# A change to a kernel

A Trainium2 kernel in Tile for eight cores. Each change is traced through the code before it is run; then its result is given, and at the end why.

## The inputs

From the reference program:

~~~python
kernel_name = 'mk_macaron_d1_jaxref_r8_3f96a9'
~~~

The reference program's inputs, by name, type and shape, before any split over the cores:

~~~text
L0_attn_x: bfloat16 [2, 1024, 128]
L0_attn_W_in: bfloat16 [128, 128]
L0_attn_W_k: bfloat16 [256, 128]
L0_attn_W_v: bfloat16 [256, 128]
L0_attn_W_q: bfloat16 [256, 128]
L0_attn_W_beta: bfloat16 [256, 128]
L0_attn_b_beta: bfloat16 [8, 32]
L0_attn_W_out: bfloat16 [128, 256]
L0_ffn_centroids: bfloat16 [64, 128]
L0_ffn_expert_biases: bfloat16 [64]
L0_ffn_Ws_up: bfloat16 [128, 64]
L0_ffn_Ws_down: bfloat16 [64, 128]
L0_ffn_W_up: bfloat16 [64, 128, 64]
L0_ffn_W_down: bfloat16 [64, 64, 128]
~~~

## The kernel

This version passes the check below.

~~~python
import contextlib
from concourse import mybir
import concourse.bass as bass
from concourse.masks import make_identity
F32 = mybir.dt.float32
BF = mybir.dt.bfloat16
AF = mybir.ActivationFunctionType
OP = mybir.AluOpType
AX = mybir.AxisListType
D = 128
E = 64
NP = E // 2
TOK = 256
HALO = 64
GS = 16
W = HALO - GS
DECAY = 0.85
L = 32
C = TOK // L
T = TOK + HALO
NS = W + L
SEAM = 1.5 * 2.0 ** -7
def input_shard_spec():
    return {}
class Ctx:
    pass
def load_consts(g):
    nc, cp = g.nc, g.cp
    ins = g.ins
    g.eps = cp.tile([128, 1], F32, name="eps")
    nc.vector.memset(g.eps[:], 1e-5)
    g.junk = cp.tile([128, 1], F32, name="junk")
    g.identf = cp.tile([128, 128], F32, name="identf")
    make_identity(nc, g.identf[:])
    g.ident = cp.tile([128, 128], BF, name="ident")
    nc.vector.tensor_copy(g.ident[:], g.identf[:])
    preload(g, AF.Sqrt, g.eps)
def preload(g, func, after):
    g.nc.scalar.activation(g.junk[:1], after[:1, :1], func, scale=0.0)
def load_weights(g):
    nc, cp, ins = g.nc, g.cp, g.ins
    g.wup = cp.tile([128, E, 64], BF, name="wup")
    g.wdn = cp.tile([128, 2, NP // 2, D], BF, name="wdn")
    g.cent = cp.tile([64, D], BF, name="cent")
    g.brep = cp.tile([128, E], BF, name="brep")
    g.wsup = cp.tile([128, 128], BF, name="wsup")
    g.wsdn = cp.tile([128, D], BF, name="wsdn")
    def up(eng, lo, hi):
        eng.dma_start(out=g.wup[:, lo:hi, :], in_=ins["L0_ffn_W_up"][lo:hi, :, :].rearrange("e d f -> d e f"))
    def down(eng, a, lo, hi):
        src = ins["L0_ffn_W_down"][32 * a:32 * a + 32, :, :].rearrange("e (i r) d -> (e i) r d", i=4)
        eng.dma_start(out=g.wdn[:, a, lo:hi, :], in_=src[:, lo:hi, :])
    nc.gpsimd.memset(g.wsup[:, 64:], 0.0)
    nc.gpsimd.memset(g.wsdn[64:], 0.0)
    nc.scalar.dma_start(out=g.cent[:], in_=ins["L0_ffn_centroids"][:, :])
    nc.scalar.dma_start(out=g.brep[:], in_=ins["L0_ffn_expert_biases"][:].unsqueeze(0).to_broadcast([128, E]))
    nc.scalar.dma_start(out=g.wsup[:, :64], in_=ins["L0_ffn_Ws_up"][:, :])
    up(nc.scalar, 0, 8)
    nc.gpsimd.dma_start(out=g.wsdn[:64], in_=ins["L0_ffn_Ws_down"][:, :])
    up(nc.sync, 8, 20)
    up(nc.sync, 20, 32)
    for r in (0, 8):
        down(nc.sync, 0, r, r + 8)
    up(nc.sync, 32, 48)
    up(nc.sync, 48, 64)
    for r in (0, 8):
        down(nc.sync, 1, r, r + 8)
def load_attention_weights(g):
    nc, cp, ins = g.nc, g.cp, g.ins
    g.wnat = {}
    for n, ch in (("W_in", 1), ("W_k", 2), ("W_q", 2), ("W_v", 2), ("W_beta", 2)):
        t = cp.tile([128, ch, D], BF, name="nat_" + n)
        nc.sync.dma_start(out=t[:], in_=ins["L0_attn_" + n][:, :].rearrange("(c p) d -> p c d", p=128))
        g.wnat[n] = t
    g.wonat = cp.tile([128, 256], BF, name="nat_wo")
    nc.sync.dma_start(out=g.wonat[:], in_=ins["L0_attn_W_out"][:, :])
    g.bb = cp.tile([1, 256], BF, name="bb")
    nc.sync.dma_start(out=g.bb[:], in_=ins["L0_attn_b_beta"][:, :].rearrange("h n -> (h n)").unsqueeze(0))
def build_consts(g):
    nc, cp = g.nc, g.cp
    t = g.irep0 = cp.tile([128, 32], F32, name="irep0")
    nc.vector.tensor_reduce(t[:], g.identf[:].rearrange("p (u i) -> p i u", u=4), axis=AX.X, op=OP.add)
    g.irep = cp.tile([128, 4, 32], BF, name="irep")
    nc.vector.tensor_copy(g.irep[:], t[:].unsqueeze(1).to_broadcast([128, 4, 32]))
def build_masks(g):
    nc, cp = g.nc, g.cp
    t2 = cp.tile([128, 4], F32, name="cmask0")
    nc.vector.tensor_reduce(t2[:], g.identf[:].rearrange("p (a c x) -> p c a x", a=4, c=4), axis=AX.XY, op=OP.add)
    g.cmask = cp.tile([128, 4, 32], BF, name="cmask")
    nc.vector.tensor_copy(g.cmask[:], t2[:].unsqueeze(2).to_broadcast([128, 4, 32]))
def build_key_masks(g):
    nc, cp = g.nc, g.cp
    g.ksc = cp.tile([128, 1], F32, name="ksc")
    nc.vector.tensor_reduce(g.ksc[:], g.identf[:].rearrange("p (b x) -> p b x", x=8)[:, :, 0:4], axis=AX.XY, op=OP.add,
                            negate=True)
    g.kmask = cp.tile([128, 4, 32], BF, name="kmask")
    nc.vector.tensor_scalar(g.kmask[:], g.cmask[:], g.ksc[:], None, op0=OP.mult)
def build_rest(g):
    nc, cp = g.nc, g.cp
    g.bones = cp.tile([128, 128], BF, name="bones")
    nc.gpsimd.memset(g.bones[:], 0.0)
    for u in range(4):
        nc.gpsimd.memset(g.bones[32 * u:32 * u + 32, 32 * u:32 * u + 32], 1.0)
    g.bonesf = cp.tile([128, 128], F32, name="bonesf")
    nc.gpsimd.tensor_copy(g.bonesf[:], g.bones[:])
    g.onesf = cp.tile([128, 128], F32, name="onesf")
    nc.gpsimd.memset(g.onesf[:], 1.0)
    g.ones = cp.tile([1, 128], BF, name="ones")
    nc.gpsimd.memset(g.ones[:], 1.0)
    hmt = cp.tile([128, 8], F32, name="hmt")
    nc.gpsimd.memset(hmt[:], 1.0)
    nc.gpsimd.memset(hmt[:, 0:8:4], 0.0)
    g.hm = cp.tile([128, 1], F32, name="hm")
    pv = nc.gpsimd.partition_id()
    nc.gpsimd.tensor_copy(g.hm[:], hmt[:, bass.ds(pv, 1)])
    rk = cp.tile([128, 32], F32, name="rk")
    for i in range(32):
        nc.gpsimd.memset(rk[:, i:i + 1], -DECAY ** (GS - 1 - i) if i < GS else 0.0)
    nc.gpsimd.tensor_tensor(rk[:], rk[:], g.irep0[:], op=OP.mult)
    g.rk = rk
def build_weights(g):
    g.gw = g.cp.tile([128, 1], F32, name="gw")
    g.nc.vector.tensor_reduce(g.gw[:], g.rk[:], axis=AX.X, op=OP.add)
def alloc_scan(g):
    nc, cp = g.nc, g.cp
    NB, G = T // L, C // 2
    def zeroed(shape, name, eng):
        t = cp.tile(shape, BF, name=name)
        dims = "abcde"[:len(shape) - 1]
        eng.memset(t[:].rearrange("p %s -> p (%s)" % (" ".join(dims), " ".join(dims))).bitcast(F32), 0.0)
        return t
    g.KQ = zeroed([128, L, NB, 2, 8], "KQ", nc.gpsimd)
    g.VT = zeroed([128, L, NB, 2, 8], "VT", nc.gpsimd)
    g.DR = [[zeroed([128, 128], "DR%d_%d" % (q, k), nc.gpsimd) for k in range(3)] for q in range(G)]
    g.DH = [zeroed([128, L + 1, 128], "DH%d" % q, nc.gpsimd) for q in range(G)]
    g.xstart = [cp.tile([128, 128], BF, name="xst%d" % q) for q in range(G)]
    g.xend = [cp.tile([128, 128], BF, name="xen%d" % q) for q in range(G)]
def transpose_weight(g, bank, n):
    src = g.wnat[n]
    ch = src.shape[1]
    t = g.wT[n] = g.cp.tile([128, ch * 128], BF, name="T_" + n)
    p = bank(BF)
    for c in range(ch):
        g.nc.tensor.transpose(p[:, c * 128:c * 128 + 128], src[:, c, :], g.ident[:])
    yield 1
    g.nc.vector.tensor_copy(t[:], p[:, :ch * 128])
def transpose_w_out(g, bank):
    nc, cp = g.nc, g.cp
    wrep = cp.tile([128, 4, 2, 2, 32], BF, name="wrep")
    g.worep = cp.tile([128, 4, D], BF, name="worep")
    for c in range(2):
        yield 1
        nc.vector.tensor_copy(wrep[:, :, c], g.wonat[:].rearrange("p (h u i) -> p u h i", h=2, u=4))
        yield 1
    for h in range(0, 4, 2):
        p = bank(BF)
        for k in range(2):
            nc.tensor.transpose(p[:, k * 128:k * 128 + 128], wrep[:, h + k].rearrange("p c h i -> p (c h i)"), g.ident[:])
        yield 1
        nc.vector.tensor_copy(g.worep[:, h:h + 2, :].rearrange("p h d -> p (h d)"), p[:, :256])
        yield 1
def later(fn, *args):
    yield 1
    fn(*args)
def ln_stats(g, sb, xt, sizes):
    nc = g.nc
    k = len(sizes)
    mv = sb.tile([128, k, 2], F32, name="ln_mv", tag="ln_mv", bufs=1)
    rs = sb.tile([128, k], F32, name="ln_rs", tag="ln_rs", bufs=1)
    if min(sizes) < 128:
        nc.vector.memset(mv[:], 1.0)
    sts = [sb.tile([128, 6], F32, name="ln_st") for _ in sizes]
    for i, n in enumerate(sizes):
        nc.vector.bn_stats(sts[i][:n], xt[i][:n])
    for i, n in enumerate(sizes):
        nc.vector.bn_aggr(mv[:n, i, :], sts[i][:n])
    nc.scalar.activation(rs[:], mv[:, :, 1], AF.Sqrt, bias=g.eps[:])
    preload(g, AF.Silu, rs)
    ri = sb.tile([128, k], F32, name="ln_ri", tag="ln_ri", bufs=1)
    nc.vector.reciprocal(ri[:], rs[:])
    return mv, ri
def layernorm(g, sb, xt, sizes, outs):
    mv, ri = ln_stats(g, sb, xt, sizes)
    for i, n in enumerate(sizes):
        g.nc.vector.tensor_scalar(outs[i][:n], xt[i][:n], mv[:n, i, 0:1], ri[:n, i:i + 1], op0=OP.subtract, op1=OP.mult)
def ffn(g, src, dst, sizes, tagp, then=None, mid={}, ph_bufs=2, ahead=4, warm=0, ordered=False):
    nc, tc = g.nc, g.tc
    offs = [sum(sizes[:i]) for i in range(len(sizes))]
    tiles = list(enumerate(sizes))
    TT = sum(sizes)
    wide = len(sizes) > 2
    with tc.sbuf_pool(name=tagp + "sb", bufs=1) as sb1, tc.sbuf_pool(name=tagp + "wk", bufs=3) as sb, \
            tc.psum_pool(name=tagp + "py", bufs=1) as py, tc.psum_pool(name=tagp + "pw", bufs=1) as pw, \
            tc.psum_pool(name=tagp + "ph", bufs=ph_bufs) as p1, \
            contextlib.nullcontext() if ordered else tc.manual_schedule(engines={
                mybir.EngineType.PE, mybir.EngineType.DVE, mybir.EngineType.Activation}):
        def bank(dt=F32):
            return pw.tile([128, 512 if dt == F32 else 1024], dt, name="wb", tag="wb", bufs=3)
        if wide:
            yT = py.tile([128, TT], F32, name="yT")
        else:
            ys = [py.tile([128, D], F32, name="y%d" % i) for i in range(len(sizes))]
        def junk(n):
            for _ in range(n):
                nc.tensor.matmul((yT if wide else ys[0])[:, :128], lhsT=g.ident[:], rhs=g.ident[:], start=True, stop=True)
        xdt, idt = (BF, g.ident) if wide else (F32, g.identf)
        xT = sb1.tile([128, TT], F32, name="xT")
        xnT = sb1.tile([128, TT], BF, name="xnT")
        cwT = sb1.tile([128, 2, TT], BF, name="cwT")
        s2 = sb1.tile([128, len(sizes)], F32, name="s2")
        nc.vector.memset(s2[:], 1.0)
        pt = bank(xdt)
        for i, n in tiles:
            nc.tensor.transpose(pt[:, offs[i]:offs[i] + n], src[i][:n], idt[:n, :n])
        nc.scalar.copy(xT[:], pt[:, :TT])
        junk(warm)
        pa = bank()
        for i, n in tiles:
            nc.tensor.matmul(pa[:n, E * i:E * i + E], lhsT=xT[:, offs[i]:offs[i] + n], rhs=g.centT[:], start=True, stop=True)
        mv, ri = ln_stats(g, sb, src, sizes)
        xns = [sb1.tile([128, D], BF, name="xn%d" % i) for i in range(len(sizes))]
        for i, n in tiles:
            nc.vector.tensor_scalar(xns[i][:n], src[i][:n], mv[:n, i, 0:1], ri[:n, i:i + 1], op0=OP.subtract, op1=OP.mult)
        hri = sb1.tile([128, len(sizes)], F32, name="hri")
        nc.vector.tensor_scalar(hri[:], ri[:], 0.5, None, op0=OP.mult)
        pt = bank(BF)
        for i, n in tiles:
            nc.tensor.transpose(pt[:, offs[i]:offs[i] + n], xns[i][:n], g.ident[:n, :n])
        nc.scalar.copy(xnT[:], pt[:, :TT])
        bis, ths = [], []
        for i, n in tiles:
            bi = sb.tile([128, E], F32, name="bi")
            nc.vector.scalar_tensor_tensor(bi[:n], pa[:n, E * i:E * i + E], ri[:n, i:i + 1], g.brep[:n], op0=OP.mult, op1=OP.add)
            bis.append(bi)
        for i, n in tiles:
            th = sb.tile([128, E], F32, name="th")
            nc.scalar.activation(th[:n], pa[:n, E * i:E * i + E], AF.Tanh, scale=hri[:n, i:i + 1])
            ths.append(th)
        m8s, rps, mks, w2s = ([sb.tile([128, k], F32, name=nm) for _ in sizes]
                              for nm, k in (("m8", 8), ("rp", E), ("mk", E), ("w2", E)))
        for i, n in tiles:
            nc.vector.max(m8s[i][:n], bis[i][:n])
        for i, n in tiles:
            nc.vector.match_replace(out=rps[i][:n], in_to_replace=m8s[i][:n], in_values=bis[i][:n], imm_value=-3.0e38)
        for i, n in tiles:
            nc.vector.tensor_tensor(mks[i][:n], rps[i][:n], bis[i][:n], op=OP.not_equal)
        for i, n in tiles:
            nc.vector.scalar_tensor_tensor(w2s[i][:n], ths[i][:n], 1.0, mks[i][:n], op0=OP.add, op1=OP.mult, accum_out=s2[:n, i:i + 1])
        r2 = sb.tile([128, len(sizes)], F32, name="r2", bufs=1)
        nc.vector.tensor_scalar(r2[:], s2[:], 2e-8, None, op0=OP.add)
        nc.vector.reciprocal(r2[:], r2[:])
        def expert_weights(a, wait=False):
            cws = []
            if wait:
                yield 1
            for i, n in tiles:
                cw = sb.tile([128, 32, 4], BF, name="cw")
                nc.vector.tensor_scalar(cw[:n], w2s[i][:n, 32 * a:32 * a + 32].unsqueeze(2).to_broadcast([n, 32, 4]),
                                        r2[:n, i:i + 1], None, op0=OP.mult)
                cws.append(cw)
            yield 1
            pc = bank(BF)
            for i, n in tiles:
                nc.tensor.transpose(pc[:, offs[i]:offs[i] + n], cws[i][:n].rearrange("p e i -> p (e i)"), g.ident[:n, :n])
            yield 1
            nc.vector.tensor_copy(cwT[:, a, :], pc[:, :TT])
        def down(w, hw, start, stop):
            if wide:
                nc.tensor.matmul(yT[:], lhsT=w, rhs=hw, start=start, stop=stop)
            else:
                for i, n in tiles:
                    nc.tensor.matmul(ys[i][:n], lhsT=hw[:, offs[i]:offs[i] + n], rhs=w, start=start, stop=stop)
        groups = list(range(-2, NP, 2))
        hs = {}
        def first(p):
            ph = p1.tile([128, 2, 512 if wide else TT], F32, name="ph", tag="ph")
            k = 1 if p < 0 else 2
            for c in range(k):
                a, r = divmod(p + c, NP // 2)
                w = g.wsup[:] if p < 0 else g.wup[:, 32 * a:32 * a + 32, :].rearrange("d e (i r) -> d (e i) r", i=4)[:, :, r]
                nc.tensor.matmul(ph[:, c, :TT], lhsT=w, rhs=xnT[:], start=True, stop=True)
            h = hs[p] = sb1.tile([128, k, TT], BF, name="h%d" % p)
            nc.scalar.activation(h[:], ph[:, :k, :TT], AF.Silu)
        def second(p):
            if p < 0:
                down(g.wsdn[:], hs[p][:, 0], True, False)
                return
            a, r = divmod(p, NP // 2)
            hw = sb.tile([128, 2, TT], BF, name="hw")
            nc.vector.tensor_tensor(hw[:], hs[p][:], cwT[:, a, :].unsqueeze(1).to_broadcast([128, 2, TT]), op=OP.mult)
            for c in range(2):
                down(g.wdn[:, a, r + c, :], hw[:, c], False, p + c == NP - 1)
        side = []
        for k in range(len(groups) + ahead):
            if k in mid:
                side.append(mid[k](bank))
            if k == ahead + 2:
                side.append(expert_weights(1, True))
            if k < len(groups):
                first(groups[k])
            if k == ahead - 1:
                for _ in expert_weights(0):
                    pass
            side = [x for x in side if next(x, None) is not None]
            if k >= ahead:
                second(groups[k - ahead])
            side = [x for x in side if next(x, None) is not None]
        if then:
            preload(g, then, hs[groups[-1]][:, 0])
        if wide:
            ysb = sb1.tile([128, TT], F32, name="ysb")
            nc.vector.tensor_copy(ysb[:], yT[:])
            ys = [bank()[:, :D] for _ in sizes]
            for i, n in tiles:
                nc.tensor.transpose(ys[i][:n], ysb[:, offs[i]:offs[i] + n], g.identf[:])
        for i, n in tiles:
            nc.vector.scalar_tensor_tensor(dst[i][:n], ys[i][:n], 0.5, src[i][:n], op0=OP.mult, op1=OP.add)
def warm_up(g, bank, n):
    for _ in range(n):
        g.nc.tensor.matmul(bank[:], lhsT=g.ident[:], rhs=g.wup[:, 0:8, :].rearrange("p e f -> p (e f)"), start=True, stop=True)
def attention(g, xt, sizes):
    nc, tc = g.nc, g.tc
    offs = [sum(sizes[:i]) for i in range(len(sizes))]
    NB = T // L
    G = C // 2
    with tc.sbuf_pool(name="at", bufs=1) as a1, tc.sbuf_pool(name="atw", bufs=2) as aw:
        KQ, VT, DH, DR = g.KQ, g.VT, g.DH, g.DR
        brep = a1.tile([128, L, NB, 64], BF, name="betarep")
        KN2 = a1.tile([128, NS, 128], BF, name="KN2")
        xnT = a1.tile([128, T], BF, name="axnT")
        xpT = a1.tile([128, 1 + T + L - 1], BF, name="axpT")
        xps = a1.tile([128, L, NB], BF, name="axps")
        nc.gpsimd.memset(xpT[:], 0.0)
        xp = xpT[:, 1:1 + T]
        bd = nc.dram_tensor("beta_d", [4, T, 64], BF)
        AHEAD = 8
        def window(t, s):
            b, r = divmod(s, L)
            return t[:, r, b:b + C, :, :].rearrange("p c h x -> p (c h x)")
        with tc.psum_pool(name="ap0", bufs=8) as p0:
            def bank(dt=F32):
                return p0.tile([128, 512 if dt == F32 else 1024], dt, name="bk", tag="bk")
            xns = [aw.tile([128, D], BF, name="axn%d" % i, bufs=1) for i in range(len(sizes))]
            mv, ri = ln_stats(g, aw, xt, sizes)
            for i, n in enumerate(sizes):
                (nc.gpsimd if i == 2 else nc.vector).tensor_scalar(xns[i][:n], xt[i][:n], mv[:n, i, 0:1], ri[:n, i:i + 1],
                                                                   op0=OP.subtract, op1=OP.mult)
            px = bank()
            for i, n in enumerate(sizes):
                o = offs[i]
                pt = bank(BF)
                nc.tensor.transpose(pt[:, :n], xns[i][:n], g.ident[:n, :n])
                (nc.scalar.copy if i == 2 else nc.vector.tensor_copy)(xnT[:, o:o + n] if i == 0 else xnT[:, HALO + i - 1:T:2], pt[:, :n])
            nc.tensor.matmul(px[:, :T], lhsT=g.wT["W_in"][:], rhs=xnT[:], start=True, stop=True)
            nc.scalar.activation(xp[:, :HALO], px[:, :HALO], AF.Silu, scale=g.hm[:])
            nc.scalar.activation(xp[:, HALO:], px[:, HALO:T], AF.Silu)
            nc.vector.tensor_copy(xps[:].rearrange("p s b -> p b s"), xpT[:, 1 + GS:1 + GS + T].rearrange("p (b s) -> p b s", s=L))
            cs = [slice(hh * 128, hh * 128 + 128) for hh in range(2)]
            ss = aw.tile([128, 3, 8], F32, name="ss", bufs=1)
            nc.gpsimd.memset(ss[:], 1.0)
            order = tc.manual_schedule(engines={mybir.EngineType.PE, mybir.EngineType.DVE, mybir.EngineType.Activation,
                                                mybir.EngineType.Pool})
            order.__enter__()
            pk = [bank() for _ in sizes]
            kt = [aw.tile([128, 256], BF, name="kt%d" % i, bufs=1) for i in range(len(sizes))]
            for i, n in enumerate(sizes):
                nc.tensor.matmul(pk[i][:n, :256], lhsT=xp[:, offs[i]:offs[i] + n], rhs=g.wT["W_k"][:], start=True, stop=True)
                sq = aw.tile([128, 256], F32, name="sq", bufs=3)
                nc.scalar.activation(sq[:n], pk[i][:n, :256], AF.Square)
                nc.vector.tensor_reduce(ss[:n, i, :], sq[:n].rearrange("p (h j) -> p h j", h=8), axis=AX.X, op=OP.add)
            def blocks(dst, src, eng, us=range(4)):
                for u in us:
                    r = slice(32 * u, 32 * u + 32)
                    eng(dst(u)[r].rearrange("p s b -> p b s"), src[r].rearrange("p (b s) -> p b s", s=L))
            act, dve, pool = nc.scalar.copy, nc.vector.tensor_copy, nc.gpsimd.tensor_copy
            xf = xps[:].rearrange("p s b -> p (s b)")
            pbs = []
            for o in range(0, T, 128):
                n = min(128, T - o)
                pb = bank()
                nc.tensor.matmul(pb[:n, :256], lhsT=g.ones[:, :n], rhs=g.bb[:], start=True, stop=False)
                nc.tensor.matmul(pb[:n, :256], lhsT=xf[:, o:o + n], rhs=g.wT["W_beta"][:], start=False, stop=True)
                pbs.append((o, n, pb))
            def beta(o, n, pb):
                tb = aw.tile([128, 256], F32, name="tb", bufs=3)
                nc.scalar.activation(tb[:n], pb[:n, :256], AF.Tanh, scale=0.5)
                bt = aw.tile([128, 4, 2, 32], BF, name="bt", bufs=3)
                nc.vector.tensor_scalar(bt[:n].rearrange("p u h i -> p h u i"), tb[:n].rearrange("p (h u i) -> p h u i", h=2, u=4),
                                        0.5, 0.5, op0=OP.mult, op1=OP.add)
                nc.sync.dma_start(out=bd[:, o:o + n, :].rearrange("u t x -> t u x"), in_=bt[:n].rearrange("p u h i -> p u (h i)"))
                bl = brep[:].rearrange("p s b x -> p (s b) x")
                for lo, hi in ((0, 10), (10, 40), (40, 128)) if o == 0 else ((o, o + n),):
                    src = bd[:, lo:hi, :].rearrange("u t x -> u (t x)").unsqueeze(1).to_broadcast([4, 32, (hi - lo) * 64])
                    nc.sync.dma_start(out=bl[:, lo:hi, :].rearrange("p t x -> p (t x)"), in_=src)
            beta(*pbs[0])
            rn = aw.tile([128, 3, 8], F32, name="rn", bufs=1)
            preload(g, AF.Sqrt, sq)
            nc.scalar.activation(rn[:], ss[:], AF.Sqrt)
            preload(g, AF.Silu, rn[:, 0])
            pvs = []
            for hh in range(2):
                pv = bank()
                nc.tensor.matmul(pv[:, :T], lhsT=g.wT["W_v"][:, cs[hh]], rhs=xpT[:, 1 + GS:1 + GS + T], start=True, stop=True)
                pvs.append(pv[:, :T])
            def v_blocks(hh, eng, us):
                blocks(lambda u: VT[:, :, :, hh, u], pvs[hh], eng, us)
            vs = aw.tile([128, T], BF, name="vs", bufs=1)
            nc.vector.tensor_copy(vs[:], pvs[0])
            blocks(lambda u: VT[:, :, :, 0, u], vs[:], pool)
            v_blocks(1, dve, (0,))
            ra = aw.tile([128, 3, 8], F32, name="ra", bufs=1)
            nc.vector.tensor_scalar(ra[:], rn[:], -1.0, -1e-6, op0=OP.mult, op1=OP.add)
            nc.vector.reciprocal(ra[:], ra[:])
            for i, n in enumerate(sizes):
                nc.vector.tensor_tensor(kt[i][:n].rearrange("p (h j) -> p h j", h=8), pk[i][:n, :256].rearrange("p (h j) -> p h j", h=8),
                                        ra[:n, i, :].unsqueeze(2).to_broadcast([n, 8, 32]), op=OP.mult)
            for k in (1, 2):
                beta(*pbs[k])
            v_blocks(1, act, (2, 3))
            pkT = [bank(BF) for _ in range(2)]
            for hh in range(2):
                nc.tensor.transpose(pkT[hh][:, T:T + GS], DR[0][0][:GS, :], g.ident[:GS, :GS])
            for i, n in enumerate(sizes):
                for hh in range(2):
                    nc.tensor.transpose(pkT[hh][:, offs[i]:offs[i] + n], kt[i][:n, cs[hh]], g.ident[:n, :n])
            pgv = []
            for i, n in enumerate(sizes):
                pv = bank()
                nc.tensor.matmul(pv[:n, :256], lhsT=xp[:, offs[i]:offs[i] + n], rhs=g.wT["W_v"][:], start=True, stop=True)
                pgv.append(pv)
            gv = []
            for i, n in enumerate(sizes):
                t = aw.tile([128, 256], BF, name="gv%d" % i, bufs=1)
                nc.scalar.activation(t[:n], pgv[i][:n, :256], AF.Copy, scale=g.gw[:n])
                gv.append(t)
            for hh in range(2):
                blocks(lambda u: KQ[:, :, :, hh, u], pkT[hh][:, GS:GS + T], dve)
            pkf = bank()
            for hh in range(2):
                pq = bank()
                nc.tensor.matmul(pq[:, :T], lhsT=g.wT["W_q"][:, cs[hh]], rhs=xpT[:, GS:GS + T], start=True, stop=True)
                blocks(lambda u: KQ[:, :, :, hh, 4 + u], pq[:, :T], act)
            v_blocks(1, dve, (1,))
            X0 = a1.tile([128, G, 2, 2, 32], BF, name="X0")
            X = [X0[:, q].rearrange("p c h i -> p (c h i)") for q in range(G)]
            warm_up(g, pkf, 3)
            for row, cs_ in enumerate(((0, 2, 6), (1, 3, 7), (4,), (5,))):
                pg = bank()
                for k, c in enumerate(cs_):
                    tok = L * c
                    i = 0 if tok < HALO else 1 + (tok - HALO) // 128
                    r = slice(tok - offs[i], tok - offs[i] + 32)
                    for h in range(8):
                        hh, u = divmod(h, 4)
                        nc.tensor.matmul(pg[32 * u:32 * u + 32, 64 * k + 32 * hh:64 * k + 32 * hh + 32], lhsT=kt[i][r, 32 * h:32 * h + 32],
                                         rhs=gv[i][r, 32 * h:32 * h + 32], start=True, stop=True)
                for k, n in ((0, 2), (2, 1)) if len(cs_) == 3 else ((0, 1),):
                    q, cl = divmod(cs_[k], 2)
                    nc.scalar.copy(X0[:, q:q + n, cl].rearrange("p q h i -> p q (h i)"),
                                   pg[:, 64 * k:64 * (k + n)].rearrange("p (q x) -> p q x", q=n))
            warm_up(g, pkf, 3)
            pkn = pkf[:].bitcast(BF)
            for s in range(AHEAD):
                nc.tensor.transpose(pkn[:, s * 128:s * 128 + 128], window(KQ, s), g.ident[:])
            for s, n, eng in ((0, 4, dve), (4, 4, dve)):
                eng(KN2[:, s:s + n, :].rearrange("p s x -> p (s x)"), pkn[:, s * 128:(s + n) * 128])
            order.__exit__(None, None, None)
        cell = a1.tile([128, 2, 4, C, L], BF, name="cell")
        xstart, xend = g.xstart, g.xend
        with tc.psum_pool(name="pu", bufs=1) as pu, tc.psum_pool(name="pr", bufs=3) as pr, \
                tc.psum_pool(name="pm", bufs=1) as pm, tc.sbuf_pool(name="xs", bufs=2) as xs:
            def kn_transpose(s0, n):
                pk = pm.tile([128, n, 128], BF, name="pkn", tag="pm")
                for s in range(s0, s0 + n):
                    nc.tensor.transpose(pk[:, s - s0, :], window(KQ, s), g.ident[:])
                return s0, n, pk
            def kn_evacuate(s0, n, pk):
                if s0 < W:
                    nc.scalar.copy(KN2[:, s0:s0 + n, :], pk[:])
                else:
                    nc.scalar.activation(KN2[:, s0:s0 + n, :], pk[:], AF.Copy, scale=g.ksc[:])
            def cell_tile(pool=pm):
                return pool.tile([128, 8, C, 2, 4], F32, name="pto", tag="pm")
            def cell_mm(pt, s0, lo, hi):
                for s in range(s0 + lo, s0 + hi):
                    for q in range(G):
                        idq = g.ident[:, 32 * q:32 * q + 32].rearrange("p (a x) -> p a x", x=8)[:, :, 4:8]
                        nc.tensor.matmul(pt[:, s - s0, 2 * q:2 * q + 2].rearrange("p c h u -> p (c h u)"),
                                         lhsT=DH[q][:, s + 1, :], rhs=idq, start=True, stop=True)
            def cell_act(s0, n, pt):
                sil = g.sil = aw.tile([128, n, C, 2, 4], BF, name="sil")
                nc.scalar.activation(sil[:].rearrange("p s c h u -> p (s c h u)"), pt[:].rearrange("p s c h u -> p (s c h u)"), AF.Silu)
                for hh in range(2):
                    nc.vector.tensor_tensor(cell[:, hh, :, :, s0:s0 + n].rearrange("p u c s -> p s c u"),
                                            pt[:, :, :, hh, :], sil[:, :, :, hh, :], op=OP.mult)
            cells, done = {}, (0, 0)
            Rt, bst, dlt = {}, {}, {}
            def v_mm(s, q):
                R = pr.tile([128, 128], F32, name="R", tag="R")
                Rt[s, q] = R
                if s < NS:
                    nc.tensor.matmul(R[:], lhsT=window(VT, s), rhs=g.irep[:].rearrange("p c i -> p (c i)"),
                                     start=True, stop=False)
            def front(s, q):
                rows = slice(32 * q, 32 * q + 32)
                R = Rt.pop((s, q))
                nc.tensor.matmul(R[:], lhsT=window(KQ, s), rhs=X[q], start=s == NS, stop=True)
                if s < NS:
                    bs = xs.tile([128, 2, 64], BF, name="bs%d" % q)
                    b, r = divmod(s, L)
                    (nc.gpsimd if q % 2 == 0 else nc.vector).tensor_tensor(
                        bs[:], X[q].rearrange("p (c x) -> p c x", c=2), brep[:, r, b + 2 * q:b + 2 * q + 2, :], op=OP.mult)
                    bst[s, q] = bs
                dl = DH[q][:, s - W, :] if s >= W else DR[q][s % 3][:]
                nc.vector.tensor_tensor(dl[rows], R[rows, :], (g.cmask if s >= W else g.kmask)[rows].rearrange("p c i -> p (c i)"), op=OP.mult)
                dlt[s, q] = dl
            Ut = {}
            def back_b(s, q):
                if s == NS:
                    return
                bs = bst.pop((s, q))
                U = pu.tile([128, 128], F32, name="U%d" % q)
                nc.tensor.matmul(U[:], lhsT=g.ident[:], rhs=bs[:].rearrange("p c x -> p (c x)"), start=True, stop=False)
                Ut[s, q] = U
            def back(s, q):
                dl = dlt.pop((s, q))
                if s == NS:
                    return
                U = Ut.pop((s, q))
                nc.tensor.matmul(U[:], lhsT=KN2[:, s, :], rhs=dl, start=False, stop=True)
                xn = xstart[q] if s == W - 1 else xend[q] if s == NS - 1 else xs.tile([128, 128], BF, name="X%d" % q)
                nc.scalar.activation(xn[:], U[:], AF.Tanh)
                X[q] = xn[:]
            ticks = [(s, q) for s in range(NS + 1) for q in range(G)]
            with tc.manual_schedule(engines={mybir.EngineType.PE, mybir.EngineType.DVE, mybir.EngineType.Activation,
                                             mybir.EngineType.Pool}):
                v_mm(*ticks[0])
                for n in range(len(ticks) + 2):
                    q = n % G
                    prev = ticks[n - 2] if n >= 2 else None
                    if q == 0 and n < len(ticks):
                        front(*ticks[n])
                    if prev:
                        back_b(*prev)
                    kn = q == 3 and n // G + AHEAD < NS
                    if kn:
                        kn = kn_transpose(n // G + AHEAD, 1)
                    if prev and q >= 2:
                        back(*prev)
                    if kn:
                        kn_evacuate(*kn)
                    if q > 0 and n < len(ticks):
                        front(*ticks[n])
                    if prev and q < 2:
                        back(*prev)
                    if n + 1 < len(ticks):
                        v_mm(*ticks[n + 1])
                    m = n - G * (NS - AHEAD + 1)
                    if m >= 0 and m % 2 == 0:
                        blk, part = divmod(m // 2, 8)
                        if blk < 2 and 8 * blk + part + W < n // G - 1:
                            if part == 0:
                                cells[blk] = cell_tile()
                            cell_mm(cells[blk], 8 * blk, part, part + 1)
                            done = blk, part + 1
                            if part == 7 and n + G < len(ticks):
                                cell_act(8 * blk, 8, cells.pop(blk))
                blk, part = done
                if blk in cells:
                    if part < 8:
                        cell_mm(cells[blk], 8 * blk, part, 8)
                    cell_act(8 * blk, 8, cells.pop(blk))
        with tc.psum_pool(name="pc", bufs=3) as pc, \
                tc.manual_schedule(engines={mybir.EngineType.PE, mybir.EngineType.DVE, mybir.EngineType.Activation}):
            for blk in range(blk + 1, L // 8):
                pt = cell_tile(pc)
                cell_mm(pt, 8 * blk, 0, 8)
                cell_act(8 * blk, 8, pt)
            preload(g, AF.Sqrt, g.sil[:, 0, 0, 0])
        with tc.psum_pool(name="pyo", bufs=1) as pyo:
            for tt in range(2):
                yo = pyo.tile([128, D], F32, name="yo%d" % tt)
                for h in range(8):
                    hh, u = divmod(h, 4)
                    nc.tensor.matmul(yo[:], lhsT=cell[:, hh, u].rearrange("p c s -> p (c s)")[:, tt:TOK:2],
                                     rhs=g.worep[:, u, :], start=h == 0, stop=h == 7)
                nc.vector.tensor_tensor(xt[1 + tt][:], xt[1 + tt][:], yo[:], op=OP.add)
def seam_errors(g, ends):
    nc, sb = g.nc, g.cp
    gp = nc.gpsimd
    end = sb.tile([128, 8, 64], F32, name="end")
    dif = sb.tile([128, 8, 64], F32, name="dif")
    pp = gp.partition_id()
    for q in range(4):
        n = 2 if q < 3 else 1
        gp.tensor_copy(end[:, 2 * q + 1:2 * q + 1 + n, :].rearrange("p a f -> p (a f)"), g.xend[q][:, :64 * n])
    gp.tensor_scalar(end[:, 0], ends[:, bass.ds((pp + 7) % 8, 1), :].rearrange("p a f -> p (a f)"), g.hm[:], None, op0=OP.mult)
    for q in range(4):
        gp.tensor_tensor(dif[:, 2 * q:2 * q + 2].rearrange("p a f -> p (a f)"), g.xstart[q][:],
                         end[:, 2 * q:2 * q + 2].rearrange("p a f -> p (a f)"), op=OP.subtract)
    gp.tensor_tensor(dif[:], dif[:], dif[:], op=OP.mult)
    gp.tensor_scalar(end[:], end[:], SEAM, None, op0=OP.mult)
    gp.tensor_tensor(end[:], end[:], end[:], op=OP.mult)
    gp.tensor_tensor(dif[:], dif[:], end[:], op=OP.subtract)
    v = dif[:].rearrange("p c (h i) -> p (c h) i", h=2)
    k = 16
    while k:
        gp.tensor_tensor(v[:, :, 0:k], v[:, :, 0:k], v[:, :, k:2 * k], op=OP.add)
        k //= 2
    return v[:, :, 0]
def seam_flag(g, bank, dsum, flag):
    nc, sb = g.nc, g.cp
    pe = bank()
    nc.tensor.matmul(pe[:, :16], lhsT=g.bonesf[:], rhs=dsum, start=True, stop=True)
    yield 1
    worst = sb.tile([128, 1], F32, name="worst")
    nc.vector.tensor_reduce(worst[:], pe[:, :16], axis=AX.X, op=OP.max)
    over = sb.tile([128, 1], F32, name="over")
    nc.vector.tensor_scalar(over[:], worst[:], 0.0, None, op0=OP.is_gt)
    yield 1
    pe = bank()
    nc.tensor.matmul(pe[:, :1], lhsT=g.onesf[:], rhs=over[:], start=True, stop=True)
    yield 1
    nc.vector.tensor_scalar(flag, pe[:, :1], 0.5, None, op0=OP.is_gt)
def sequential(g, of):
    nc, tc, ins = g.nc, g.tc, g.ins
    NT, H = 2048, 256
    xf = ins["L0_attn_x"][:, :, :].rearrange("b t d -> (b t) d")
    x1d = nc.dram_tensor("x1_d", [NT, D], F32)
    kqd = nc.dram_tensor("kq_d", [NT, 2, H], F32)
    with tc.sbuf_pool(name="sqs", bufs=1) as sp:
        vb = sp.tile([128, 2, 2, NT], F32, name="vb")
        sqT = sp.tile([128, 2, NT], F32, name="sqT")
        S = sp.tile([128, 4, 32], F32, name="S")
        woT = sp.tile([128, 2, D], F32, name="woT")
        bbc = sp.tile([128, 2], F32, name="bbc")
        wof = sp.tile([128, 256], F32, name="wof")
        nc.vector.tensor_copy(wof[:], g.wonat[:])
        with tc.psum_pool(name="sq0", bufs=2) as ps:
            for hh in range(2):
                p = ps.tile([128, 128], F32, name="pwo")
                nc.tensor.transpose(p[:], wof[:, hh * 128:hh * 128 + 128], g.identf[:])
                nc.vector.tensor_copy(woT[:, hh, :], p[:])
                pb = ps.tile([128, 1], F32, name="pbb")
                nc.tensor.matmul(pb[:], lhsT=g.bb[:, hh * 128:hh * 128 + 128], rhs=g.ones[:, :1], start=True, stop=True)
                nc.vector.tensor_scalar(bbc[:, hh:hh + 1], pb[:], 0.5, None, op0=OP.mult)
        def load(sb, src, r, dt):
            ts = []
            for i in range(2):
                t = sb.tile([128, D], F32, name="lx%d" % i)
                if dt == F32:
                    nc.sync.dma_start(out=t[:], in_=src[bass.ds(r * 256 + 128 * i, 128), :])
                else:
                    b = sb.tile([128, D], dt, name="lb%d" % i)
                    nc.sync.dma_start(out=b[:], in_=src[bass.ds(r * 256 + 128 * i, 128), :])
                    nc.vector.tensor_copy(t[:], b[:])
                ts.append(t)
            return ts
        with tc.For_i(0, 8, 1) as r, tc.sbuf_pool(name="sq1", bufs=1) as sb:
            xt = load(sb, xf, r, BF)
            ffn(g, xt, xt, [128, 128], "s1")
            for i in range(2):
                nc.sync.dma_start(out=x1d[bass.ds(r * 256 + 128 * i, 128), :], in_=xt[i][:])
            xns = [sb.tile([128, D], BF, name="sxn%d" % i) for i in range(2)]
            layernorm(g, sb, xt, [128, 128], xns)
            xnT = sb.tile([128, 256], BF, name="sxnT")
            xpT = sb.tile([128, 256], BF, name="sxpT")
            with tc.psum_pool(name="sq1p", bufs=1) as ps:
                for i in range(2):
                    pt = ps.tile([128, 128], BF, name="spt")
                    nc.tensor.transpose(pt[:], xns[i][:], g.ident[:])
                    nc.vector.tensor_copy(xnT[:, 128 * i:128 * i + 128], pt[:])
                px = ps.tile([128, 256], F32, name="spx")
                nc.tensor.matmul(px[:], lhsT=g.wT["W_in"][:], rhs=xnT[:], start=True, stop=True)
                nc.scalar.activation(xpT[:], px[:], AF.Silu)
                for hh in range(2):
                    cs = slice(hh * 128, hh * 128 + 128)
                    pv = ps.tile([128, 256], F32, name="spv")
                    nc.tensor.matmul(pv[:], lhsT=g.wT["W_v"][:, cs], rhs=xpT[:], start=True, stop=True)
                    nc.vector.tensor_copy(vb[:, 0, hh, bass.ds(r * 256, 256)], pv[:])
                    pb = ps.tile([128, 256], F32, name="spb")
                    nc.tensor.matmul(pb[:], lhsT=g.wT["W_beta"][:, cs], rhs=xpT[:], start=True, stop=True)
                    th = sb.tile([128, 256], F32, name="sth%d" % hh)
                    nc.scalar.activation(th[:], pb[:], AF.Tanh, scale=0.5, bias=bbc[:, hh:hh + 1])
                    nc.vector.tensor_scalar(vb[:, 1, hh, bass.ds(r * 256, 256)], th[:], 0.5, 0.5, op0=OP.mult, op1=OP.add)
                for i in range(2):
                    kq = sb.tile([128, 2, H], F32, name="skq%d" % i)
                    pk = ps.tile([128, 256], F32, name="spk")
                    nc.tensor.matmul(pk[:], lhsT=xpT[:, 128 * i:128 * i + 128], rhs=g.wT["W_k"][:], start=True, stop=True)
                    ksq = sb.tile([128, 256], F32, name="sksq%d" % i)
                    nc.scalar.activation(ksq[:], pk[:], AF.Square)
                    nr = sb.tile([128, 8], F32, name="snr%d" % i)
                    nc.vector.tensor_reduce(nr[:], ksq[:].rearrange("p (h j) -> p h j", h=8), axis=AX.X, op=OP.add)
                    nc.scalar.activation(nr[:], nr[:], AF.Sqrt)
                    nc.vector.tensor_scalar(nr[:], nr[:], 1e-6, None, op0=OP.add)
                    nc.vector.reciprocal(nr[:], nr[:])
                    nc.vector.tensor_tensor(kq[:, 0, :].rearrange("p (u h j) -> p h u j", u=4, h=2),
                                            pk[:].rearrange("p (h u j) -> p h u j", u=4, h=2),
                                            nr[:].rearrange("p (h u) -> p h u", h=2).unsqueeze(3).to_broadcast([128, 2, 4, 32]), op=OP.mult)
                    pq = ps.tile([128, 256], F32, name="spq")
                    nc.tensor.matmul(pq[:], lhsT=xpT[:, 128 * i:128 * i + 128], rhs=g.wT["W_q"][:], start=True, stop=True)
                    nc.vector.tensor_copy(kq[:, 1, :].rearrange("p (u h j) -> p h u j", u=4, h=2),
                                          pq[:].rearrange("p (h u j) -> p h u j", u=4, h=2))
                    nc.sync.dma_start(out=kqd[bass.ds(r * 256 + 128 * i, 128), :, :], in_=kq[:])
        nc.vector.memset(S[:], 0.0)
        TB = 16
        with tc.For_i(0, 1024, TB) as t0, tc.sbuf_pool(name="sq2", bufs=1) as sb, tc.sbuf_pool(name="sq3", bufs=2) as wk:
            KQ = sb.tile([128, 2, TB, 2, 2, 32], F32, name="sKQ")
            for u in range(4):
                for b in range(2):
                    for w in range(2):
                        src = kqd[bass.ds(t0 + b * 1024, TB), w, :].rearrange("t (u x) -> t u x", u=4)[:, u, :]
                        nc.sync.dma_start(out=KQ[32 * u:32 * u + 32, b, :, w].rearrange("p t h j -> p t (h j)"),
                                          in_=src.unsqueeze(0).to_broadcast([32, TB, 64]))
            vbl = sb.tile([128, 2, TB, 2, 2], F32, name="vbl")
            for w in range(2):
                for b in range(2):
                    for hh in range(2):
                        nc.vector.tensor_copy(vbl[:, w, :, b, hh], vb[:, w, hh, bass.ds(t0 + b * 1024, TB)])
            sq = sb.tile([128, TB, 4], F32, name="ssq")
            for t in range(TB):
                kn, q = (KQ[:, :, t, w, :, :] for w in range(2))
                v, be = (vbl[:, w, t, :, :].rearrange("p b h -> p (b h)") for w in range(2))
                m = wk.tile([128, 4, 32], F32, name="sm")
                m4 = m[:].rearrange("p (b h) j -> p b h j", b=2)
                S4 = S[:].rearrange("p (b h) j -> p b h j", b=2)
                nc.vector.tensor_tensor(m4, S4, kn, op=OP.mult)
                dl = wk.tile([128, 4], F32, name="sdl")
                nc.vector.tensor_reduce(dl[:], m[:], axis=AX.X, op=OP.add)
                nc.vector.tensor_tensor(dl[:], v, dl[:], op=OP.subtract)
                nc.vector.tensor_tensor(m4, kn, dl[:].rearrange("p (b h) -> p b h", b=2).unsqueeze(3).to_broadcast([128, 2, 2, 32]), op=OP.mult)
                nc.vector.tensor_tensor(S[:], S[:], be.unsqueeze(2).to_broadcast([128, 4, 32]), op=OP.mult)
                nc.vector.tensor_tensor(S[:], S[:], m[:], op=OP.add)
                nc.scalar.activation(S[:], S[:], AF.Tanh)
                m2 = wk.tile([128, 4, 32], F32, name="sm2")
                nc.vector.tensor_tensor(m2[:].rearrange("p (b h) j -> p b h j", b=2), S4, q, op=OP.mult)
                nc.vector.tensor_reduce(sq[:, t, :], m2[:], axis=AX.X, op=OP.add)
            for b in range(2):
                for hh in range(2):
                    nc.vector.tensor_copy(sqT[:, hh, bass.ds(t0 + b * 1024, TB)], sq[:, :, 2 * b + hh])
        with tc.For_i(0, 8, 1) as r, tc.sbuf_pool(name="sq4", bufs=1) as sb:
            xt = load(sb, x1d, r, F32)
            ce = sb.tile([128, 2, 256], F32, name="sce")
            for hh in range(2):
                nc.scalar.activation(ce[:, hh, :], sqT[:, hh, bass.ds(r * 256, 256)], AF.Silu)
                nc.vector.tensor_tensor(ce[:, hh, :], ce[:, hh, :], sqT[:, hh, bass.ds(r * 256, 256)], op=OP.mult)
            with tc.psum_pool(name="sq4p", bufs=1) as ps:
                for i in range(2):
                    yo = ps.tile([128, D], F32, name="syo%d" % i)
                    for hh in range(2):
                        nc.tensor.matmul(yo[:], lhsT=ce[:, hh, 128 * i:128 * i + 128], rhs=woT[:, hh, :], start=hh == 0, stop=hh == 1)
                    nc.vector.tensor_tensor(xt[i][:], xt[i][:], yo[:], op=OP.add)
            ffn(g, xt, xt, [128, 128], "s2")
            for i in range(2):
                o = sb.tile([128, D], BF, name="so%d" % i)
                nc.vector.tensor_copy(o[:], xt[i][:])
                nc.sync.dma_start(out=of[bass.ds(r * 256 + 128 * i, 128), :], in_=o[:])
def kernel(tc, ins, outs):
    nc = tc.nc
    g = Ctx()
    g.nc, g.tc, g.ins = nc, tc, ins
    out = outs[0]
    with tc.sbuf_pool(name="const", bufs=1) as cp:
        g.cp = cp
        pid = nc.sync.partition_id()
        xf = ins["L0_attn_x"][:, :, :].rearrange("b t d -> (b t) d")
        xb0 = cp.tile([128, D], BF, name="xb0")
        xb1 = cp.tile([128, 2, D], BF, name="xb1")
        xb = [xb0[:], xb1[:, 0, :], xb1[:, 1, :]]
        hoff = ((pid + 7) % 8) * TOK + TOK - HALO
        nc.sync.dma_start(out=xb1[:], in_=xf[bass.ds(pid * 256, 256), :].rearrange("(p t) d -> p t d", t=2))
        nc.sync.dma_start(out=xb0[:HALO], in_=xf[bass.ds(hoff, HALO), :])
        order = tc.manual_schedule(engines={mybir.EngineType.PE, mybir.EngineType.DVE, mybir.EngineType.Activation,
                                            mybir.EngineType.Pool})
        order.__enter__()
        load_consts(g)
        load_weights(g)
        sizes = [HALO, 128, 128]
        xt = [cp.tile([128, D], F32, name="xt%d" % i) for i in range(3)]
        g.centT = cp.tile([128, E], F32, name="centT")
        with tc.psum_pool(name="pw", bufs=1) as ps:
            cm = cp.tile([64, 1], F32, name="cm")
            nc.vector.tensor_reduce(cm[:], g.cent[:], axis=AX.X, op=OP.add, negate=True)
            centc = cp.tile([64, D], F32, name="centc")
            nc.vector.tensor_scalar(cm[:], cm[:], 1.0 / D, None, op0=OP.mult)
            nc.vector.tensor_scalar(centc[:], g.cent[:], cm[:], None, op0=OP.add)
            pcn = ps.tile([128, 64], F32, name="pcn", tag="tr")
            pj = ps.tile([128, 128], F32, name="pj")
            for _ in range(12):
                nc.tensor.matmul(pj[:], lhsT=g.ident[:], rhs=g.ident[:], start=True, stop=True)
            nc.tensor.transpose(pcn[:], centc[:], g.identf[:64, :64])
            nc.scalar.copy(g.centT[:], pcn[:])
        load_attention_weights(g)
        g.wT = {}
        mid = {5: lambda bank: later(build_consts, g), 6: lambda bank: later(build_masks, g),
               7: lambda bank: later(build_key_masks, g), 8: lambda bank: later(build_rest, g),
               9: lambda bank: later(alloc_scan, g), 18: lambda bank: later(build_weights, g),
               16: lambda bank: transpose_w_out(g, bank)}
        for k, n in zip((11, 12, 13, 14, 15), ("W_in", "W_k", "W_q", "W_v", "W_beta")):
            mid[k] = lambda bank, n=n: transpose_weight(g, bank, n)
        ffn(g, xb, xt, sizes, "f1", AF.Sqrt, mid, warm=4, ordered=True)
        order.__exit__(None, None, None)
        attention(g, xt, sizes)
        every = cp.tile([128, 8, 2 * D + 8], BF, name="every")
        ends = cp.tile([128, 8, 64], BF, name="ends")
        with tc.collective(replica_groups=[list(range(8))], shared_outs=[every[:], ends[:]], sems=2) as cc:
            recv, recv2 = cc.sems
            cc.remote_dma_broadcast_einops(ends[:], g.xend[3][:, 64:], remote_sem=recv2, repeat="R p f -> S p R f")
            mine = cp.tile([128, 2 * D + 8], BF, name="mine")
            nc.gpsimd.memset(mine[:, 2 * D:], 0.0)
            cc.wait_inc(recv2, 16, acquire=[ends[:]])
            dsum = seam_errors(g, ends)
            ffn(g, xt[1:], [mine[:, i * D:(i + 1) * D] for i in range(2)], sizes[1:], "f2",
                mid={13: lambda bank: seam_flag(g, bank, dsum, mine[:, 2 * D:2 * D + 1])}, ph_bufs=3, ahead=5, warm=4)
            cc.remote_dma_broadcast_einops(every[:], mine[:], remote_sem=recv, repeat="R p f -> S p R f")
            cc.wait_inc(recv, 16, acquire=[every[:]])
        of = out[:, :, :].rearrange("b t d -> (b t) d")
        nc.sync.dma_start(out=of.rearrange("(r p t) d -> p r (t d)", r=8, t=2), in_=every[:, :, :2 * D])
        redo = cp.tile([1, 1], mybir.dt.int32, name="redo")
        nc.vector.tensor_reduce(redo[:], every[:1, :, 2 * D:2 * D + 1], axis=AX.XY, op=OP.max)
        with tc.If(nc.values_load(redo[:], min_val=0, max_val=1) > 0):
            sequential(g, of)
~~~

## The check

Each version is built for the chip and then run in the instruction-level simulator with its race detector on. The run must end, and the outputs must be finite and agree with the reference within bounds. A version can fail by a data race, a semaphore race, a deadlock, NaN or inf, wrong values, a read of memory that it has not written, or a refusal by the build. The simulator fills memory that was never written with NaN and refuses most reads of bytes that still belong to an earlier tile. Tile gives a tile its slot at its first write; tiles of one tag take their slots in the order in which the code first writes them, while other ready work may be reordered; a deadlock over slots is found when the kernel is built.

## Change 1, to the kernel above

~~~diff
--- before.py
+++ after.py
@@ -340,7 +340,11 @@
         with tc.psum_pool(name="ap0", bufs=8) as p0:
             def bank(dt=F32):
                 return p0.tile([128, 512 if dt == F32 else 1024], dt, name="bk", tag="bk")
+            order = tc.manual_schedule(engines={mybir.EngineType.PE, mybir.EngineType.DVE, mybir.EngineType.Activation,
+                                                mybir.EngineType.Pool})
+            order.__enter__()
             xns = [aw.tile([128, D], BF, name="axn%d" % i, bufs=1) for i in range(len(sizes))]
+            warm_up(g, bank(), 5)
             mv, ri = ln_stats(g, aw, xt, sizes)
             for i, n in enumerate(sizes):
                 (nc.gpsimd if i == 2 else nc.vector).tensor_scalar(xns[i][:n], xt[i][:n], mv[:n, i, 0:1], ri[:n, i:i + 1],
@@ -358,9 +362,6 @@
             cs = [slice(hh * 128, hh * 128 + 128) for hh in range(2)]
             ss = aw.tile([128, 3, 8], F32, name="ss", bufs=1)
             nc.gpsimd.memset(ss[:], 1.0)
-            order = tc.manual_schedule(engines={mybir.EngineType.PE, mybir.EngineType.DVE, mybir.EngineType.Activation,
-                                                mybir.EngineType.Pool})
-            order.__enter__()
             pk = [bank() for _ in sizes]
             kt = [aw.tile([128, 256], BF, name="kt%d" % i, bufs=1) for i in range(len(sizes))]
             for i, n in enumerate(sizes):
@@ -381,6 +382,13 @@
                 nc.tensor.matmul(pb[:n, :256], lhsT=g.ones[:, :n], rhs=g.bb[:], start=True, stop=False)
                 nc.tensor.matmul(pb[:n, :256], lhsT=xf[:, o:o + n], rhs=g.wT["W_beta"][:], start=False, stop=True)
                 pbs.append((o, n, pb))
+                if o:
+                    continue
+                pvs = []
+                for hh in range(2):
+                    pv = bank()
+                    nc.tensor.matmul(pv[:, :T], lhsT=g.wT["W_v"][:, cs[hh]], rhs=xpT[:, 1 + GS:1 + GS + T], start=True, stop=True)
+                    pvs.append(pv[:, :T])
             def beta(o, n, pb):
                 tb = aw.tile([128, 256], F32, name="tb", bufs=3)
                 nc.scalar.activation(tb[:n], pb[:n, :256], AF.Tanh, scale=0.5)
@@ -397,11 +405,6 @@
             preload(g, AF.Sqrt, sq)
             nc.scalar.activation(rn[:], ss[:], AF.Sqrt)
             preload(g, AF.Silu, rn[:, 0])
-            pvs = []
-            for hh in range(2):
-                pv = bank()
-                nc.tensor.matmul(pv[:, :T], lhsT=g.wT["W_v"][:, cs[hh]], rhs=xpT[:, 1 + GS:1 + GS + T], start=True, stop=True)
-                pvs.append(pv[:, :T])
             def v_blocks(hh, eng, us):
                 blocks(lambda u: VT[:, :, :, hh, u], pvs[hh], eng, us)
             vs = aw.tile([128, T], BF, name="vs", bufs=1)
~~~

### Trace

1. The hunks in order.
 - Hunk 1 opens the `tc.manual_schedule` for PE, DVE, Activation and Pool right after `def bank`, before the layernorm of `attention`. It also adds `warm_up(g, bank(), 5)`, which takes one more tile of PSUM tag `bk` (8 slots).
 - Hunk 2 removes the old opening after `nc.gpsimd.memset(ss[:], 1.0)`. The layernorm, the transposes, the `W_in` matmul, the `xp` activations and the `xps` copy now lie inside the manual order.
 - Hunk 3 moves the two `W_v` matmuls (`pvs`, two `bk` tiles) into the `pbs` loop, on the trip with `o == 0`.
 - Hunk 4 removes them from their old place after the `Sqrt`/`Silu` preloads.

2. `warm_up(g, bank(), 5)`: are the operands legal and written? The output is `bank[:]` of a `[128, 512]` F32 tile, 2048 bytes, one bank. The Trainium skill's PSUM page limits a matmul output to one bank of 512 fp32, which this meets exactly. `lhsT` is `g.ident`, written in `load_consts`. `rhs` is `g.wup[:, 0:8, :]`, 8*64 = 512 BF columns, written by `up(nc.scalar, 0, 8)`. Each matmul has `start=True, stop=True`. The tile is never read, like `pj`, so its release depends only on its five writers. Legal.

3. Slots of tag `bk`, by first write. The warm tile takes slot 0; `pt` for i = 0, 1, 2 takes slots 1, 2, 3; `px`, first written by the `W_in` matmul, takes slot 4; `pk[0..2]` take slots 5, 6, 7. Then `pb` for o = 0 needs a slot. Slot 0 is free once the five matmuls end, and they precede it on PE. `pv` for hh = 0 and 1 follow, then `pb` for o = 128 and for o = 256. They need four more slots, those of the three `pt` tiles and of `px`. The `pt` tiles free at the copies into `xnT`, and `px` frees at the two `Silu` activations. All of those come earlier in the code than these matmuls. Live at the end: 3 `pk`, 3 `pb`, 2 `pv`, that is 8 of 8.

4. After that the next `bk` tiles are `pkT[0]` and `pkT[1]`. `pb` of o = 0 frees at the `Tanh` in `beta(*pbs[0])`, `pv` 0 at `nc.vector.tensor_copy(vs[:], pvs[0])`, and `pk` at the `kt` products; none of these needs `pkT`. At `pq` for hh = 0 the live set can be `pv` 1, two `pkT`, three `pgv`, `pkf`, one `pq`: 8. The next `pq` waits on `pgv` (read by the `AF.Copy` activations) or on `pkT`, both earlier in code. The `bk` tag closes.

5. The moved `pvs`: does `xpT[:, 1 + GS:1 + GS + T]` have its bytes? The first column is 17 and the last is 336. `xpT` is `1 + 320 + 31` = 352 wide, zeroed by the Pool memset, then columns 1 to 320 are filled by the two activations. Both precede the new place. `cs` is defined before the loop. `pvs` is created once, because `if o: continue` skips it at o = 128 and 256. The name `pv` is reused later without harm, since `pvs` holds the slices. Closed.

6. The block newly put under manual order now has its DVE stream fixed to the code's order, so every tag whose live tiles exceed its slots must be checked. `ln_stats(g, aw, xt, sizes)` is the first code there. `aw` is `tc.sbuf_pool(name="atw", bufs=2)`, and `sizes` is `[64, 128, 128]`, three entries. `mv`, `rs` and `ri` have `bufs=1` and one tile each.

7. `sts = [sb.tile([128, 6], F32, name="ln_st") for _ in sizes]` makes three tiles of one name with no `bufs`. Do they share a tag? In `zeroed`, many tiles are bound to the same variable `t` in `cp` with `bufs=1` and all stay live under different names, so an explicit name sets the tag. Three `ln_st` tiles therefore share the pool's 2 slots.

8. The DVE order by hand: the memset of `mv` (since 64 < 128); `bn_stats(sts[0][:64])` takes slot 0; `bn_stats(sts[1])` takes slot 1; `bn_stats(sts[2])` needs a third slot. A slot is released only when the last reader of `sts[0]` or `sts[1]` is done, which is `bn_aggr(mv[:n, i, :], sts[i][:n])` in the following loop. Those are DVE instructions behind `bn_stats(sts[2])` in the code.

9. Does anything let `bn_aggr` of i = 0 go first? In the kernel before the change this call stood outside the manual schedule, so the scheduler could place the ready `bn_aggr` for i = 0 ahead of the third `bn_stats`. With DVE among the engines of the manual schedule, that freedom is gone: `bn_stats(sts[2])` waits for a slot, `bn_aggr(sts[0])` waits behind it on DVE. No other engine reads `ln_st`, so nothing else can free a slot. The cycle is complete.

10. Is this contradicted by the first `ffn`, which also runs `ln_stats` on three tiles under manual order? There `sb` is `tc.sbuf_pool(name=tagp + "wk", bufs=3)`, three slots for three `ln_st` tiles, so it passes. The second `ffn` and `sequential` use two sizes. Only the attention call has three tiles on two slots.

11. The rest of the newly ordered block: `xns` have distinct names `axn%d`, with one slot each. Pool runs the `xpT` memset, then the i = 2 `tensor_scalar`, then the `ss` memset; none of these waits on later Pool work. Other tags in `aw` that hold three tiles, `sq`, `tb` and `bt`, carry `bufs=3`. No second cycle appears there.

12. Weighing: the moved matmuls and the extra PSUM tile close. The `ln_st` cycle does not depend on timing: three tiles, two slots, and all three first writes on DVE before the first release. It is met while the build allocates slots. The forecast is a deadlock found at build.

Verdict before the run: it deadlocks (chance of passing: 4 in 100).

### Result

The version deadlocked.

~~~text
concourse.bass_interp.DeadlockException: Deadlock detected!
Tile ln_st_649 (needed by I-652, InstBNStats from kernel.py::174) is waiting for a slot of tag 'ln_st' (without tag= or offset=, a tile's tag is its name) of pool 'atw' (bufs=2); all of that tag's slots are held by ln_st_647, ln_st_648.
If the tiles on a line above must be live at the same time, raise bufs= for their tag or give some of them another tag.
Core 0, ins I-653, InstBNStatsAggregate from kernel.py::176 deadlocked waiting for instruction I-652, InstBNStats from kernel.py::174 to start in instruction I-653
Core 0, ins I-654, InstBNStatsAggregate from kernel.py::176 deadlocked waiting for instruction I-653, InstBNStatsAggregate from kernel.py::176 to start in instruction I-654
Core 0, ins I-655, InstBNStatsAggregate from kernel.py::176 deadlocked waiting for instruction I-652, InstBNStats from kernel.py::174 to complete in instruction I-655
Core 0, ins I-655, InstBNStatsAggregate from kernel.py::176 deadlocked waiting for instruction I-654, InstBNStatsAggregate from kernel.py::176 to start in instruction I-655
Core 0, ins I-656, InstActivation from kernel.py::177 deadlocked waiting for instruction I-655, InstBNStatsAggregate from kernel.py::176 to complete in instruction I-656
Core 0, ins I-656, InstActivation from kernel.py::177 deadlocked waiting for instruction I-654, InstBNStatsAggregate from kernel.py::176 to complete in instruction I-656
Core 0, ins I-657, InstActivation from kernel.py::39 deadlocked waiting for instruction I-656, InstActivation from kernel.py::177 to complete in instruction I-657
Core 0, ins I-659, InstReciprocal from kernel.py::180 deadlocked waiting for instruction I-656, InstActivation from kernel.py::177 to complete in instruction I-659
Core 0, ins I-659, InstReciprocal from kernels/tile_own_b01
~~~

## Trying a fix

Step 9 found it: ln_st_649, wanted by I-652 at line 174, is sts[2]; ln_st_647 and ln_st_648 are sts[0] and sts[1], released only by the aggregates at line 176. The message is cut after the reciprocal I-659. One slot per entry of sizes breaks the cycle.

~~~diff
--- before.py
+++ after.py
@@ -170,5 +170,5 @@
     if min(sizes) < 128:
         nc.vector.memset(mv[:], 1.0)
-    sts = [sb.tile([128, 6], F32, name="ln_st") for _ in sizes]
+    sts = [sb.tile([128, 6], F32, name="ln_st", bufs=k) for _ in sizes]
     for i, n in enumerate(sizes):
         nc.vector.bn_stats(sts[i][:n], xt[i][:n])
~~~

With k = 3 in attention, all three bn_stats find a slot before any bn_aggr. The first ffn keeps three slots, the second needs two, and sequential's layernorm rises from one to two. Each tile is 24 bytes per partition, so space is a small risk. The main risk is a hidden second cycle among the newly ordered lines; the bk count of 8 closes on paper. Chance of passing: 88 in 100.

The patched version passed the check.

The run confirms the cycle and shows no second fault in the check; the patched version was not run on a chip. The patch cures the fault for the check and keeps every hunk of the change. What it gives up: in the `ffn` calls with two sizes, `bufs=k` lowers `ln_st` from three slots to two, so one spare slot is lost. It also covers the `layernorm` call in `sequential`.

## Why change 1 failed

The deciding rule is that tiles of one tag share its slots, and a slot frees only after the last use of its tile. The message states the shared slots. Its I-653 line shows DVE kept in the code's order.

The passing kernel has the same three tiles on two slots. There the call preceded `order.__enter__()`, so a ready `bn_aggr` could likely be placed before the third `bn_stats`.

On a chip. The build stops while the instructions are being ordered, so no program exists and nothing reaches a chip.

The trace in hindsight. The forecast of a deadlock was right, and steps 7 to 9 decided it.

Step 4 is false: "`pv` 1, two `pkT`, three `pgv`, `pkf`, one `pq`: 8". `pkf` is first written by `warm_up(g, pkf, 3)`, after both `pq` tiles, so the set is 7, and the second `pq` fills the eighth slot. "The next `pq` waits on `pgv`" falls with it; `pkf` is the ninth and waits, on readers that come earlier in the code, so the tag still closes.

Step 10 is right that `sequential` uses two sizes, but it leaves out the slots of the `layernorm` call there: two `ln_st` tiles in pool `sq1` with `bufs=1`, outside any manual schedule. Step 11 lists the `xpT` memset with the newly ordered block, but `nc.gpsimd.memset(xpT[:], 0.0)` stands before the moved `order.__enter__()` and so outside it; this does not change the verdict.

The patched version passed with the moved `W_v` matmuls and the extra `bk` tile in place, so for the check neither brings a fault.

To carry over. When a manual schedule is extended over more code, helper calls included, count each tag's tiles against that tag's slots in the pool in use. Then check whether the last uses that free a slot must wait for the write that needs it, behind it on the same engine or through a chain over other engines.
